# Set-up phase of a gated cross-attention and expert-FFN kernel: warm-up operand, PSUM bank assignment for context and bias transposes, and earlier start of the key product

A Trainium2 kernel in raw Bass, reviewed for correctness before it was run.

## The reference

~~~python
import numpy as np
import jax
import jax.numpy as jnp
def _softmax(x, axis=-1):
    return jax.nn.softmax(x, axis=axis)
def _gelu(x):
    return jax.nn.gelu(x, approximate=True)
def _silu(x):
    return jax.nn.silu(x)
def _sigmoid(x):
    return jax.nn.sigmoid(x)
def _layernorm(x, axis=-1, eps=1e-05):
    m = jnp.mean(x, axis=axis, keepdims=True)
    v = jnp.var(x, axis=axis, keepdims=True)
    return (x - m) / jnp.sqrt(v + eps)
def _scatter_add(tgt, idx, src, axis=0):
    return tgt.at[idx].add(src)
def _segment_sum(src, seg, n):
    return jax.ops.segment_sum(src, seg, n)
kernel_name = 'mk_flamingo_gated_d1_seqx_r4_7ca89f'
def setup_inputs(seed: int=0):
    np.random.seed(seed)
    _w = jnp.asarray
    def _rec_inputs():
        import jax
        import jax.numpy as jnp
        _rk = jax.random.key(seed)
        x = 7.22e-05 + 1 * jax.random.normal(jax.random.fold_in(_rk, 1), (1, 2048, 256), jnp.float32)
        _lenS = 2048 - jax.random.randint(jax.random.fold_in(_rk, 7), (1,), 0, max(1, 2048 // 4) + 1, jnp.int32)
        _lenS2 = 1601 - jax.random.randint(jax.random.fold_in(_rk, 8), (1,), 0, max(1, 1601 // 4) + 1, jnp.int32)
        _ctx_1024P = jax.random.normal(jax.random.fold_in(_rk, 11), (1, 16, 256), jnp.float32)
        _ctx_1024c = jax.random.dirichlet(jax.random.fold_in(_rk, 511), 0.3 * jnp.ones((16,), jnp.float32), (1, 1601))
        _ctx_1024t = jnp.einsum('bsk,bkd->bsd', _ctx_1024c, _ctx_1024P)
        _ctx_1024t = _ctx_1024t * jax.lax.rsqrt(jnp.mean(jnp.square(_ctx_1024t)) + 1e-12) * 0.953939
        ctx_1024 = 4.13588e-05 + 0.999923 * (_ctx_1024t + 0.3 * jax.random.normal(jax.random.fold_in(_rk, 611), (1, 1601, 256), jnp.float32))
        _g = jax.random.normal(jax.random.fold_in(_rk, 9001), (2, 1), jnp.float32)
        _g = jnp.sign(_g) * jnp.maximum(jnp.abs(_g), 1.0) + (_g == 0) * 1.0
        g_xattn = _g[0]
        g_ffn = _g[1]
        return (x, ctx_1024, g_xattn, g_ffn)
    x, ctx_1024, g_xattn, g_ffn = _rec_inputs()
    def _L0_xattn_setup():
        import jax, jax.numpy as jnp
        import numpy as np
        C = 256
        B, SQ, SKV = (4, 512, 512)
        key = jax.random.key(seed)
        ks = jax.random.split(key, 10)
        s = 1.0 / np.sqrt(C)
        return {'x': jax.random.normal(ks[0], (B, SQ, C), jnp.float32), 'content_embeddings': jax.random.normal(ks[1], (B, SKV, C), jnp.float32), 'Wq': jax.random.normal(ks[2], (C, C), jnp.float32) * s, 'bq': jnp.zeros((C,), jnp.float32), 'Wk': jax.random.normal(ks[3], (C, C), jnp.float32) * s, 'bk': jnp.zeros((C,), jnp.float32), 'Wv': jax.random.normal(ks[4], (C, C), jnp.float32) * s, 'bv': jnp.zeros((C,), jnp.float32), 'Wo': jax.random.normal(ks[5], (C, C), jnp.float32) * s, 'bo': jnp.zeros((C,), jnp.float32)}
    _L0_xattn_all = _L0_xattn_setup()
    _L0_xattn_in = {k: v for k, v in _L0_xattn_all.items() if k in ('Wq', 'bq', 'Wk', 'bk', 'Wv', 'bv', 'Wo', 'bo')}
    del _L0_xattn_all
    def _L0_ffn_setup():
        import jax, jax.numpy as jnp
        import numpy as np
        E = 8
        K = 2
        R = 64
        ALPHA = 128.0
        SCALING = ALPHA / R
        key = jax.random.key(seed)
        k0, k1, k2, k3 = jax.random.split(key, 4)
        B, S, D = (4, 1024, 256)
        x = jax.random.normal(k0, (B, S, D), jnp.float32)
        Wg = jax.random.normal(k1, (E, D), jnp.float32) * 0.02
        bg = jnp.zeros((E,), jnp.float32)
        W1 = jax.random.normal(k2, (E, R, D), jnp.float32) * (1.0 / np.sqrt(D))
        W2 = jax.random.normal(k3, (E, D, R), jnp.float32) * 0.02
        return {'x': x, 'Wg': Wg, 'bg': bg, 'W1': W1, 'W2': W2}
    _L0_ffn_all = _L0_ffn_setup()
    _L0_ffn_in = {k: v for k, v in _L0_ffn_all.items() if k in ('Wg', 'bg', 'W1', 'W2')}
    del _L0_ffn_all
    return {'x': x, 'ctx_1024': ctx_1024, 'g_xattn': g_xattn, 'g_ffn': g_ffn, 'L0_xattn_Wq': _L0_xattn_in['Wq'], 'L0_xattn_bq': _L0_xattn_in['bq'], 'L0_xattn_Wk': _L0_xattn_in['Wk'], 'L0_xattn_bk': _L0_xattn_in['bk'], 'L0_xattn_Wv': _L0_xattn_in['Wv'], 'L0_xattn_bv': _L0_xattn_in['bv'], 'L0_xattn_Wo': _L0_xattn_in['Wo'], 'L0_xattn_bo': _L0_xattn_in['bo'], 'L0_ffn_Wg': _L0_ffn_in['Wg'], 'L0_ffn_bg': _L0_ffn_in['bg'], 'L0_ffn_W1': _L0_ffn_in['W1'], 'L0_ffn_W2': _L0_ffn_in['W2']}
def reference(x, ctx_1024, g_xattn, g_ffn, L0_xattn_Wq, L0_xattn_bq, L0_xattn_Wk, L0_xattn_bk, L0_xattn_Wv, L0_xattn_bv, L0_xattn_Wo, L0_xattn_bo, L0_ffn_Wg, L0_ffn_bg, L0_ffn_W1, L0_ffn_W2):
    import jax
    import jax.numpy as jnp
    def _L0_xattn_ref(x, content_embeddings, Wq, bq, Wk, bk, Wv, bv, Wo, bo):
        import jax, jax.numpy as jnp
        import numpy as np
        C = 256
        B, SQ, SKV = (4, 512, 512)
        queries = x @ Wq.T + bq
        keys = content_embeddings @ Wk.T + bk
        values = content_embeddings @ Wv.T + bv
        scale = 1.0 / jnp.sqrt(jnp.asarray(C, x.dtype))
        scores = jnp.einsum('bqc,bkc->bqk', queries, keys) * scale
        attn = jax.nn.softmax(scores, axis=-1)
        attended = jnp.einsum('bqk,bkc->bqc', attn, values)
        out = x + attended
        return out @ Wo.T + bo
    def _L0_ffn_ref(x, Wg, bg, W1, W2):
        import jax, jax.numpy as jnp
        import numpy as np
        E = 8
        K = 2
        R = 64
        ALPHA = 128.0
        SCALING = ALPHA / R
        orig_shape = x.shape
        D = orig_shape[-1]
        xf = x.reshape(-1, D)
        logits = xf @ Wg.T + bg
        top_gates, top_idx = jax.lax.top_k(logits, K)
        top_gates = jax.nn.softmax(top_gates, axis=-1)
        h = jax.nn.gelu(jnp.einsum('nd,erd->enr', xf, W1), approximate=False)
        eout = SCALING * jnp.einsum('enr,edr->ned', h, W2)
        sel = jnp.take_along_axis(eout, top_idx[:, :, None], axis=1)
        out = jnp.sum(top_gates[:, :, None] * sel, axis=1)
        return out.reshape(orig_shape)
    x = x + jnp.tanh(g_xattn[0]) * _L0_xattn_ref(_layernorm(x, axis=-1), ctx_1024, L0_xattn_Wq, L0_xattn_bq, L0_xattn_Wk, L0_xattn_bk, L0_xattn_Wv, L0_xattn_bv, L0_xattn_Wo, L0_xattn_bo)
    x = x + jnp.tanh(g_ffn[0]) * _L0_ffn_ref(_layernorm(x, axis=-1), L0_ffn_Wg, L0_ffn_bg, L0_ffn_W1, L0_ffn_W2)
    return x
_drawn_inputs = setup_inputs
def setup_inputs(seed=0):
    import zlib
    import numpy as np
    out = dict(_drawn_inputs(seed))
    spreads = {'L0_xattn_bq': (0.0, 0.528),
     'L0_xattn_bk': (0.0, 0.8),
     'L0_xattn_bv': (0.0, 0.1),
     'L0_xattn_bo': (0.0, 0.1),
     'L0_ffn_bg': (0.0, 0.1)}
    factors = {}
    for name, (base, spread) in spreads.items():
        noise = np.random.default_rng([zlib.crc32(name.encode()), seed]).standard_normal(out[name].shape)
        drawn = base * np.exp(spread * noise) if base else spread * noise
        out[name] = jnp.asarray(drawn.astype(out[name].dtype))
    for name, factor in factors.items():
        out[name] = (out[name] * factor).astype(out[name].dtype)
    return out
~~~

## The kernel before

This version passed the check below.

Parts that the change does not touch are left out, as marked.

~~~python
from contextlib import ExitStack
import concourse.bass as bass
from concourse import mybir
ALU = mybir.AluOpType
ACT = mybir.ActivationFunctionType
AX_X = mybir.AxisListType.X
F32 = mybir.dt.float32
F32R = mybir.dt.float32r
U32 = mybir.dt.uint32
P = 128
EPS = 1e-5
LORA_SCALING = 2.0
def flamingo_layer(nc, x, ctx_1024, g_xattn, g_ffn, Wq, bq, Wk, bk, Wv, bv, Wo, bo, Wg, bg, W1, W2, out):
    SQ, D = x.shape[1], x.shape[2]
    KEYS = ctx_1024.shape[1]
    E, R, _ = W1.shape
    TILES = SQ // P
    DC = D // P
    FULL = KEYS // P
    REST = KEYS - FULL * P
    KT = FULL + 1
    KPAD = KEYS + KEYS % 2
    CH = 402
    CHUNKS = [(c * CH, min(CH, KPAD - c * CH)) for c in range(4)]
    GROUPS = [range(g * 4, min(g * 4 + 4, KT)) for g in range(4)]
    HALF = 2 * CH
    ER = E * R
    ET = ER // P
    UPW = ER // 2 + E // 2
    SCALE = float(D) ** -0.5
    WARM_UP = 7
    assert D == 2 * P and REST > 0 and CHUNKS[-1][0] + CHUNKS[-1][1] == KPAD and ER == 512
    assert TILES % 2 == 0 and TILES >= 8
    with ExitStack() as ctx:
        def sb(name, shape, dt=F32):
            return ctx.enter_context(nc.sbuf_tensor(name, shape, dt))
        def bank(name):
            return ctx.enter_context(nc.psum_tensor(name, [P, 512], F32))
        def sem(name):
            return ctx.enter_context(nc.semaphore(name))
        X = sb("X", [P, TILES * D])
        ident = sb("ident", [P, P])
        ctx_nat = sb("ctx_nat", [P, KT, D])
        ctxT_hi = sb("ctxT_hi", [P, DC, KPAD], F32R)
        ctxT_lo = sb("ctxT_lo", [P, DC, KPAD], F32R)
        wq = sb("wq", [P, DC, D + 1])
        wk = sb("wk", [P, DC, D])
        wv = sb("wv", [P, DC, D])
        wo = sb("wo", [P, DC, D])
        woT = sb("woT", [P, DC, D])
        woT_hi = sb("woT_hi", [P, DC, D], F32R)
        woT_lo = sb("woT_lo", [P, DC, D], F32R)
        wkq_hi = sb("wkq_hi", [P, DC, D], F32R)
        wkq_lo = sb("wkq_lo", [P, DC, D], F32R)
        wvo_hi = sb("wvo_hi", [P, DC, D], F32R)
        wvo_lo = sb("wvo_lo", [P, DC, D], F32R)
        KQ_hi = sb("KQ_hi", [P, DC, KPAD], F32R)
        KQ_lo = sb("KQ_lo", [P, DC, KPAD], F32R)
        VO_sum = sb("VO_sum", [P, 3, D])
        VO_hi = sb("VO_hi", [P, KT, D], F32R)
        VO_lo = sb("VO_lo", [P, KT, D], F32R)
# ... lines 62 to 67 left out
        ones_row = sb("ones_row", [1, P])
        small = sb("small", [P, 5])
        bqwk_row = sb("bqwk_row", [P, D])
        bqwk_used = sb("bqwk_used", [P, 2, D])
        kb_col = sb("kb_col", [P, KT])
# ... lines 73 to 110 left out
        w2T_lo = sb("w2T_lo", [P, ET, D], F32R)
        ctx_flat = ctx_nat[:].rearrange("p n d -> p (n d)")
        hid = ctx_flat[:, 0:2 * ER].rearrange("p (b e r) -> p b e r", b=2, e=E)
        zb = ctx_flat[:, 2 * ER:2 * ER + 2 * D].rearrange("p (b d) -> p b d", b=2)
        def reuse(w):
            flat, b = w[:].rearrange("p a k -> p (a k)"), 2 * ER
            return (flat[:, 0:b].rearrange("p (b a n) -> p b a n", b=2, a=ET),
                    flat[:, b:b + 2 * D].rearrange("p (b a n) -> p b a n", b=2, a=DC))
        hT_hi, zT_hi = reuse(ctxT_hi)
# ... lines 120 to 123 left out
        top_diff = sb("top_diff", [P, 2])
        top_tanh = sb("top_tanh", [P, 2])
        top_gate = sb("top_gate", [P, 2, 2])
        expert_no = sb("expert_no", [P, E])
        half_signs = sb("half_signs", [P, 2])
        halves = sb("halves", [P, 2])
        is_top = sb("is_top", [P, 2, 2, E])
        gate_two = sb("gate_two", [P, 2, 2, E])
        expert_gate = sb("expert_gate", [P, 2, E])
        S = [bank(f"S{c}") for c in range(4)]
        T = [bank(f"T{c}") for c in range(2)]
        A = bank("A")
        B = bank("B")
        ld = {n: sem("ld_" + n) for n in ("wkq", "bq", "bk", "ctx0", "ctx1", "ctx2", "wo", "wv", "bvo", "gates",
                                          "x0", "x1", "w1", "w2", "wg")}
        s_ident0 = sem("ident_zero"); s_ident = sem("ident_ready")
        s_const = sem("constants_ready")
        s_gate = sem("gate_tanh_ready"); s_fscale = sem("ffn_scale_ready")
        s_wide = sem("wide_biases_ready")
        s_wkq_mm = sem("wkq_product"); s_wkq_hi = sem("wkq_hi_ready"); s_wkq_lo = sem("wkq_lo_ready")
        s_small_mm = sem("small_products"); s_small = sem("small_ready")
        s_bqwk_mm = sem("bqwk_transposed"); s_bqwk = sem("bqwk_row_ready"); s_kbcol = sem("key_bias_column_ready")
        s_cT = sem("ctx_transposed"); s_cT_hi = sem("ctxT_hi_ready"); s_cT_lo = sem("ctxT_lo_ready")
        s_pad = sem("ctxT_pad_zero")
        s_kq_mm = sem("KQ_product"); s_kq_hi = sem("KQ_hi_ready"); s_kq_lo = sem("KQ_lo_ready")
        s_kb_mm = sem("key_bias_transposed"); s_kb = sem("key_bias_ready")
        s_woT_mm = sem("wo_transposed"); s_woT = sem("woT_ready"); s_woT_hi = sem("woT_hi_ready")
        s_woT_lo = sem("woT_lo_ready")
        s_wvo_mm = sem("wvo_product"); s_wvo_hi = sem("wvo_hi_ready"); s_wvo_lo = sem("wvo_lo_ready")
        s_vb_mm = sem("vo_bias_product"); s_vb = sem("vo_bias_ready")
        s_vo_mm = sem("VO_product"); s_vo_sum = sem("VO_sum_ready"); s_vo_hi = sem("VO_hi_ready")
        s_vo_lo = sem("VO_lo_ready")
        s_xbn = sem("x_bn_ready"); s_xmv = sem("x_mv_ready"); s_xve = sem("x_ve_ready")
        s_xpow = sem("x_rstd_ready"); s_xsh = sem("x_shift_ready")
        s_xn = sem("xn_ready"); s_xnT = sem("xn_transposed"); s_xnT_hi = sem("xnT_hi_ready")
        s_xnT_lo = sem("xnT_lo_ready")
        s_score = sem("scores_product"); s_biased = sem("scores_biased"); s_max = sem("row_max_ready")
# ... lines 161 to 173 left out
        s_idx = sem("top_idx_ready"); s_diff = sem("top_diff_ready"); s_ttanh = sem("top_tanh_ready")
        s_tgate = sem("top_gate_ready"); s_is = sem("is_top_ready"); s_two = sem("gate_two_ready")
        s_eg = sem("expert_gate_ready")
        s_gelu = sem("gelu_ready"); s_gated = sem("hidden_gated"); s_gated2 = sem("second_half_gated")
        s_hT = sem("hidden_transposed"); s_hT_hi = sem("hT_hi_ready"); s_hT_lo = sem("hT_lo_ready")
        s_down = sem("down_product"); s_final = sem("final_ready"); s_out = sem("out_stored")
        def f32(ap):
            return ap.bitcast(F32)
        def count(eng, value):
            return value if isinstance(value, int) else eng.compute_val(value)
        def tile_of(t):
            return X[:, bass.ds(t * D, D)]
        def projected(last):
            return (S[3] if last else A)[:, D:2 * D]
        def VO_bank(n):
            return (A, T[0], T[1])[n % 3]
        def key_rows(n):
            return P if n < FULL else REST
        def ctxT_part(dst, g):
            n = 2 * P if g < 6 else REST
            return (dst[:, :, g * 2 * P:g * 2 * P + n],
                    S[g % 4][:].rearrange("p (a k) -> p a k", a=2)[:, :, 0:n])
        def pT_part(dst, g):
            tiles = GROUPS[g]
            rows = key_rows(tiles[-1])
            n = len(tiles)
            return (rows, dst[0:rows, tiles[0]:tiles[0] + n, :].rearrange("p a d -> p (a d)"),
                    T[g % 2][0:rows, 0:n * P])
        def gated_half(t, h):
            half = slice(h * E // 2, (h + 1) * E // 2)
            units = hid[:, t % 2, half]
            return units, units, expert_gate[:, t % 2, half].unsqueeze(2).to_broadcast([P, E // 2, R])
        def wgT_part():
            return B[:, 0:DC * E].rearrange("p (a b n) -> p a b n", a=DC, b=2)
        block = ctx.enter_context(nc.Block())
        x_rows = x[0].rearrange("(p t) d -> p (t d)", t=TILES)
        out_rows = out[0].rearrange("(p t) d -> p (t d)", t=TILES)
        def column(v):
            return v.rearrange("(a p) -> p a", p=P)
        def row(v):
            return v.rearrange("(a d) -> a d", a=1)
        @block.sync
        def _(sp):
            full = ctx_1024[0, 0:FULL * P, :].rearrange("(p n) d -> p n d", n=FULL)
            third = FULL // 3
            for n in range(0, third, 2):
                sp.dma_start(ctx_nat[:, n:n + 2, :], full[:, n:n + 2, :]).then_inc(ld["ctx0"], 16)
            sp.dma_start(wk[:], Wk.rearrange("(a p) d -> p a d", p=P)).then_inc(ld["wkq"], 16)
            sp.dma_start(wq[:, :, 0:D], Wq.rearrange("(a p) d -> p a d", p=P)).then_inc(ld["wkq"], 16)
            sp.dma_start(ctx_nat[:, third:2 * third, :], full[:, third:2 * third, :]).then_inc(ld["ctx1"], 16)
            sp.dma_start(ctx_nat[:, 2 * third:FULL, :], full[:, 2 * third:FULL, :]).then_inc(ld["ctx2"], 16)
            sp.dma_start(ctx_nat[0:REST, FULL, :], ctx_1024[0, FULL * P:KEYS, :]).then_inc(ld["ctx2"], 16)
            sp.dma_start(wo[:], Wo.rearrange("(a p) d -> p a d", p=P)).then_inc(ld["wo"], 16)
            sp.dma_start(wv[:], Wv.rearrange("(a p) d -> p a d", p=P)).then_inc(ld["wv"], 16)
            n = TILES // 2 * D
            with nc.allow_non_contiguous_dma(reason="short vectors"):
# ... lines 230 to 232 left out
                for i, g in enumerate((g_xattn, g_ffn)):
                    sp.dma_start(gates[:, i:i + 1], row(g).to_broadcast([P, 1])).then_inc(ld["gates"], 16)
                sp.dma_start(X[:, n:2 * n], x_rows[:, n:2 * n]).then_inc(ld["x1"], 16)
                sp.dma_start(wg[:], Wg).then_inc(ld["wg"], 16)
                sp.dma_start(bg_wide[:], row(bg).to_broadcast([P, E])).then_inc(ld["wg"], 16)
            sp.dma_start(w1[:], W1.rearrange("e r d -> (e r) d").rearrange("(a p) d -> p a d", p=P)
                         ).then_inc(ld["w1"], 16)
# ... lines 240 to 250 left out
        def _(pool):
            pool.memset(ident[:], 0.0).then_inc(s_ident0, 1)
            pool.wait_ge(s_ident0, 1)
            pool.affine_select(out=ident[:], in_=ident[:], compare_op=ALU.not_equal, fill=1.0, base=0,
                               pattern=[[-1, P]], channel_multiplier=1).then_inc(s_ident, 1)
            pool.memset(minus_half[:], -0.5).then_inc(s_const, 1)
# ... lines 257 to 298 left out
            def z_moments(t0, t1):
                batch = 1 if t0 == 0 else 2
                mean, var = (z_all[:].rearrange("p (t k) -> p t k", k=2)[:, t0:t1, k] for k in (0, 1))
                pool.wait_ge(s_zall, t1)
# ... lines 303 to 315 left out
            def gate_hidden(t, par):
                pool.wait_ge(s_gelu, t + 1)
                pool.wait_ge(s_eg, t + 1)
                pool.tensor_tensor(hid[:, par], hid[:, par],
                                   expert_gate[:, par, :].unsqueeze(2).to_broadcast([P, E, R]),
                                   ALU.mult).then_inc(s_gated, 1)
            gate_hidden(0, 0)
# ... lines 323 to 325 left out
            z_moments(TILES - 2, TILES)
            gate_hidden(3, 1)
            with pool.Fori(4, TILES - 3, 2) as t:
                gate_hidden(t, 0)
                gate_hidden(t + 1, 1)
            for t in range(TILES - 2, TILES):
                pool.wait_ge(s_gelu, t + 1)
                pool.wait_ge(s_eg, t + 1)
                pool.tensor_tensor(*gated_half(t, 0), ALU.mult).then_inc(s_gated, 1)
        @block.tensor
        def _(pe):
            def three(dst, lhs_hi, lhs_lo, rhs_hi, rhs_lo, first, last):
                pe.matmul(dst, lhs_hi, rhs_hi, start=first, stop=False)
                pe.matmul(dst, lhs_hi, rhs_lo, start=False, stop=False)
                return pe.matmul(dst, lhs_lo, rhs_hi, start=False, stop=last)
            def transpose_ctx(g):
                piece, count_of = ((("ctx0", 32),) * 2 + (("ctx1", 16),) * 2 + (("ctx2", 32),) * 3)[g]
                pe.wait_ge(ld[piece], count_of)
                if g >= 4:
                    pe.wait_ge(s_cT_lo, g - 3)
                for jc in range(DC):
                    for n in [n for n in (2 * g, 2 * g + 1) if n < KT]:
                        k = key_rows(n)
                        at = jc * 2 * P + (n - 2 * g) * P
                        mm = pe.transpose(S[g % 4][:, at:at + k], ctx_nat[0:k, n, jc * P:(jc + 1) * P],
                                          ident[0:k, 0:k])
                mm.then_inc(s_cT, 1)
            pe.wait_ge(s_ident, 1)
            for _ in range(WARM_UP):
                pe.matmul(B[:, 0:P], ident[:], ident[:], start=True, stop=True)
            transpose_ctx(0)
            transpose_ctx(1)
            pe.wait_ge(ld["wkq"], 32)
            pe.wait_ge(ld["bq"], 16)
            for jc in range(DC):
                for cc in range(DC):
                    mm = pe.matmul(T[jc][:, 0:D + 1], wk[:, cc, jc * P:(jc + 1) * P], wq[:, cc, :],
                                   start=(cc == 0), stop=(cc == DC - 1))
                mm.then_inc(s_wkq_mm, 1)
            for g in range(2, 7):
                transpose_ctx(g)
            pe.wait_ge(ld["bk"], 16)
            pe.wait_ge(s_wide, 1)
            for i in range(DC + 1):
                for cc in range(DC):
                    w = wq[:, cc, i * P:(i + 1) * P] if i < DC else bq_wide[:, cc, :]
                    mm = pe.matmul(A[:, i:i + 1], w, bk_col[:, cc:cc + 1], start=(cc == 0), stop=(cc == DC - 1))
            mm.then_inc(s_small_mm, 1)
            pe.wait_ge(s_small, 2)
            for jc in range(DC):
                mm = pe.transpose(B[:, jc * P:(jc + 1) * P], small[:, 3 + jc:4 + jc].to_broadcast([P, P]), ident[:])
            mm.then_inc(s_bqwk_mm, 1)
            pe.wait_ge(ld["wo"], 16)
            pe.wait_ge(s_wkq_lo, 2)
            pe.wait_ge(s_small, 2)
            for cc in range(DC):
                for oc in range(DC):
                    mm = pe.transpose(T[0][:, cc * D + oc * P:cc * D + (oc + 1) * P],
                                      wo[:, oc, cc * P:(cc + 1) * P], ident[:])
            mm.then_inc(s_woT_mm, 1)
            pe.wait_ge(s_wkq_hi, 2)
            pe.wait_ge(s_cT_hi, 7)
            pe.wait_ge(s_cT_lo, 7)
            pe.wait_ge(s_pad, 2)
            for u in range(DC * 4):
                fc, (k0, kn) = u // 4, CHUNKS[u % 4]
                if u >= 4:
                    pe.wait_ge(s_kq_lo, u - 3)
                for jc in range(DC):
                    mm = three(S[u % 4][:, 0:kn], wkq_hi[:, jc, fc * P:(fc + 1) * P],
                               wkq_lo[:, jc, fc * P:(fc + 1) * P], ctxT_hi[:, jc, k0:k0 + kn],
                               ctxT_lo[:, jc, k0:k0 + kn], jc == 0, jc == DC - 1)
                mm.then_inc(s_kq_mm, 1)
            def transpose_xn(t, par):
                pe.wait_ge(s_xn, t + 1)
                if not isinstance(t, int) or t >= 1:
                    pe.wait_ge(s_xnT_lo, t)
                for dc in range(DC):
                    mm = pe.transpose(B[:, dc * P:(dc + 1) * P], xn[:, par, dc * P:(dc + 1) * P], ident[:])
                mm.then_inc(s_xnT, 1)
            pe.wait_ge(s_bqwk, 1)
            transpose_xn(0, 0)
            pe.wait_ge(s_woT, 1)
            pe.wait_ge(ld["wv"], 16)
            for jc in range(DC):
                for cc in range(DC):
                    mm = pe.matmul(T[1][:, jc * D:(jc + 1) * D], wv[:, cc, jc * P:(jc + 1) * P], woT[:, cc, :],
                                   start=(cc == 0), stop=(cc == DC - 1))
            mm.then_inc(s_wvo_mm, 1)
            pe.wait_ge(ld["bvo"], 32)
            pe.wait_ge(s_wide, 2)
            pe.wait_ge(s_const, E + 5)
            pe.wait_ge(s_small, 3)
            for cc in range(DC):
                pe.matmul(A[:, 0:D], bv_wide[:, cc, :], woT[:, cc, :], start=(cc == 0), stop=False)
            pe.matmul(A[:, 0:D], ones_row[:], bo_row[:], start=False, stop=True).then_inc(s_vb_mm, 1)
            for g in range(4):
                pe.wait_ge(s_kq_lo, 5 + g)
                for n in GROUPS[g]:
                    pe.wait_ge(s_kbcol, n + 1)
                    k, at = key_rows(n), (n % 4) * P
                    mm = pe.transpose(S[g][:, at:at + k], kb_col[0:k, n:n + 1].to_broadcast([k, P]), ident[0:k, 0:k])
                mm.then_inc(s_kb_mm, 1)
            def turn(t, par, g, first=False):
                if g < 2:
                    pe.wait_ge(s_exp, t * 2 + (g + 1))
                if first and g < 2:
                    pe.wait_ge(s_vo_sum, KT - 2 + g)
                if not (first and g < 2):
                    pe.wait_ge(s_pT_lo, t * 4 + (g - 1))
                for n in GROUPS[g]:
                    k, at = key_rows(n), (n % 4) * P
                    mm = pe.transpose(T[g % 2][0:k, at:at + P], probs[:, par, n * P:n * P + k], ident[:])
                mm.then_inc(s_pT, 1)
            def scores(t, par, first=False, turns=True):
                pe.wait_ge(s_xnT_hi, t + 1)
                pe.wait_ge(s_xnT_lo, t + 1)
                if isinstance(t, int) and t == 1:
                    pe.wait_ge(s_w1T_lo, 2)
                    pe.wait_ge(s_w2T_lo, 2)
                for c, (k0, kn) in enumerate(CHUNKS):
                    if first:
                        pe.wait_ge(s_kb, c + 1)
                    else:
                        pe.wait_ge(s_biased, t * 4 + (c - 3))
                    for dc in range(DC):
                        mm = three(S[c][:, 0:kn], xnT_hi[:, par, dc, :], xnT_lo[:, par, dc, :],
                                   KQ_hi[:, dc, k0:k0 + kn], KQ_lo[:, dc, k0:k0 + kn], dc == 0, dc == DC - 1)
                    mm.then_inc(s_score, 1)
                    if not first:
                        turn(t - 1, 1 - par, c, first=isinstance(t, int) and t == 1)
            def project(t, par, first=False, last=False):
                if first:
                    pe.wait_ge(s_vo_sum, KT)
                elif last:
                    pe.wait_ge(s_biased, TILES * 4)
                else:
                    pe.wait_ge(s_x1, t)
                for dc in range(DC):
# ... lines 465 to 468 left out
            def weigh(t, g):
# ... lines 470 to 475 left out
                if g == 3:
                    mm.then_inc(s_attn, 1)
            def attend(t, par, first=False, ahead=True):
                project(t, par, first)
                if first:
# ... lines 481 to 487 left out
            pe.wait_ge(s_kq_hi, 8)
            scores(0, 0, first=True)
            transpose_xn(1, 1)
            def transpose_w1():
                pe.wait_ge(ld["w1"], 16)
                pe.wait_ge(s_biased, 2)
                for dc in range(DC):
                    for et in range(ET):
                        mm = pe.transpose(S[dc][:, et * P:(et + 1) * P], w1[:, et, dc * P:(dc + 1) * P], ident[:])
                    mm.then_inc(s_w1T_mm, 1)
            def transpose_w2():
                pe.wait_ge(ld["w2"], 16 * DC)
                pe.wait_ge(s_biased, 4)
                for b in range(2):
                    for et in (2 * b, 2 * b + 1):
                        for dc in range(DC):
                            at = (et % 2) * D + dc * P
                            mm = pe.transpose(S[2 + b][:, at:at + P],
                                              w2[:, dc].rearrange("p e r -> p (e r)")[:, et * P:(et + 1) * P], ident[:])
# ... lines 507 to 541 left out
            def transpose_z(t, par, first=False):
                pe.wait_ge(s_z, t + 1)
                pe.wait_ge(s_xnT_lo, TILES) if first else pe.wait_ge(s_zT_lo, t)
                for dc in range(DC):
                    mm = pe.transpose(B[:, dc * P:(dc + 1) * P], zb[:, par, dc * P:(dc + 1) * P], ident[:])
# ... lines 547 to 578 left out
            weigh(last - 1, 2)
            transpose_z(0, 0, first=True)
            turn(last, 1, 1)
            weigh(last - 1, 3)
            turn(last, 1, 2)
            project(last, 1, last=True)
            turn(last, 1, 3)
            pe.wait_ge(s_w1T_hi, 2)
            pe.wait_ge(s_w1T_lo, 2)
            pe.wait_ge(s_wgT_hi, 1)
            up(0, 0, first=True)
            transpose_z(1, 1)
            pe.wait_ge(s_x1, last)
            weigh(last, 0)
            weigh(last, 1)
            pe.wait_ge(s_resid, TILES)
            up(1, 1, first=True)
            transpose_z(2, 0)
            weigh(last, 2)
            weigh(last, 3)
            transpose_hidden(0, 0, first=True)
            pe.wait_ge(s_w2T_hi, 2)
            pe.wait_ge(s_w2T_lo, 2)
            up(2, 0)
            transpose_z(3, 1)
            transpose_hidden(1, 1, first=True)
            down(0, 0, bank_free=(s_x1, TILES))
            up(3, 1)
# ... lines 607 to 628 left out
            for et in range(ET):
                mm = pe.transpose(T[et // 2][:, (et % 2) * P:(et % 2 + 1) * P], flat[:, et * P:(et + 1) * P], ident[:])
                if et % 2 == 1:
                    mm.then_inc(s_hT, 1)
# ... lines 633 to 643 left out
            mm.then_inc(s_down, 1)
        @block.scalar
        def _(act):
            with nc.allow_non_contiguous_dma(reason="short vectors"):
                act.dma_start(wq[:, :, D], column(bq)).then_inc(ld["bq"], 16)
                act.dma_start(bk_col[:], column(bk)).then_inc(ld["bk"], 16)
            act.preload_act_table(ACT.Exp)
            def ctx_high(g):
                act.wait_ge(s_cT, g + 1)
                act.activation(*ctxT_part(ctxT_hi, g), ACT.Copy).then_inc(s_cT_hi, 1)
            ctx_high(0)
            ctx_high(1)
            for jc in range(DC):
                act.wait_ge(s_wkq_mm, jc + 1)
                act.activation(wkq_hi[:, jc, :], T[jc][:, 0:D], ACT.Copy).then_inc(s_wkq_hi, 1)
            for g in range(2, 7):
                ctx_high(g)
            act.wait_ge(s_bqwk_mm, 1)
            act.activation(bqwk_row[:], B[:, 0:D], ACT.Copy).then_inc(s_bqwk, 1)
            act.wait_ge(s_woT_mm, 1)
            flat = lambda w: w[:].rearrange("p a d -> p (a d)")
            act.activation(flat(woT), T[0][:], ACT.Copy).then_inc(s_woT, 1)
            act.activation(flat(woT_hi), T[0][:], ACT.Copy).then_inc(s_woT_hi, 1)
            def normalize_x(t, par):
                act.wait_ge(s_xsh, t + 1)
                if not isinstance(t, int) or t >= 2:
                    act.wait_ge(s_xnT, t - 1)
                act.activation(xn[:, par, :], tile_of(t), ACT.Identity, bias=x_shift[:, par:par + 1],
                               scale=x_rstd[:, par:par + 1]).then_inc(s_xn, 1)
            def xnT_high(t, par):
                act.wait_ge(s_xnT, t + 1)
                act.activation(xnT_hi[:, par].rearrange("p a d -> p (a d)"), B[:, 0:D], ACT.Copy
                               ).then_inc(s_xnT_hi, 1)
            act.wait_ge(s_small, 3)
            for u in range(DC * 4):
                fc, (k0, kn) = u // 4, CHUNKS[u % 4]
                act.wait_ge(s_kq_mm, u + 1)
                act.activation(KQ_hi[:, fc, k0:k0 + kn], S[u % 4][:, 0:kn], ACT.Identity,
                               bias=small[:, fc:fc + 1]).then_inc(s_kq_hi, 1)
                if u == 5:
                    act.wait_ge(ld["x0"], 16)
# ... lines 685 to 687 left out
            act.wait_ge(s_wvo_mm, 1)
            act.activation(flat(wvo_hi), T[1][:], ACT.Copy).then_inc(s_wvo_hi, 1)
            act.wait_ge(s_vb_mm, 1)
            act.activation(vo_bias[:], A[:, 0:D], ACT.Copy).then_inc(s_vb, 1)
            for g in range(4):
                k0, k1 = g * 4 * P, min((g + 1) * 4 * P, KEYS)
                act.wait_ge(s_kb_mm, g + 1)
                act.activation(key_bias[:, k0:k1], S[g][:, 0:k1 - k0], ACT.Identity, bias=small[:, 2:3]
                               ).then_inc(s_kb, 1)
            act.wait_ge(ld["gates"], 32)
            act.activation(gate_tanh[:], gates[:], ACT.Tanh).then_inc(s_gate, 1)
            def exponentials(t, par, h):
                if h == 0:
                    act.wait_ge(s_ebias, t + 1)
                    if not isinstance(t, int) or t >= 2:
                        act.wait_ge(s_sum, t - 1)
                cut = slice(0, HALF) if h == 0 else slice(HALF, KEYS)
                act.activation(probs[:, par, cut], probs[:, par, cut], ACT.Exp, bias=exp_bias[:, par:par + 1],
                               scale=SCALE, accum_out=half_sum[:, par, h:h + 1]).then_inc(s_exp, 1)
            def pT_high(t, g):
                act.wait_ge(s_pT, t * 4 + (g + 1))
                rows, dst, src = pT_part(pT_hi, g)
                act.activation(dst, src, ACT.Copy).then_inc(s_pT_hi, 1)
            def w1T_high():
                for dc in range(DC):
                    act.wait_ge(s_w1T_mm, dc + 1)
                    act.activation(w1T_hi[:, dc, :, 0:ER // 2], S[dc][:].rearrange("p (b n) -> p b n", b=2), ACT.Copy
                                   ).then_inc(s_w1T_hi, 1)
            def w2T_high():
                for b in range(2):
                    act.wait_ge(s_w2T_mm, b + 1)
                    act.activation(w2T_hi[:, 2 * b:2 * b + 2, :].rearrange("p a d -> p (a d)"), S[2 + b][:],
                                   ACT.Copy).then_inc(s_w2T_hi, 1)
            def wgT_high():
                act.wait_ge(s_wgT_mm, 1)
                act.activation(w1T_hi[:, :, :, ER // 2:UPW], wgT_part(), ACT.Copy).then_inc(s_wgT_hi, 1)
            for n in range(KT):
                k = key_rows(n)
                act.wait_ge(s_vo_sum, n + 1)
                act.activation(VO_hi[0:k, n, :], VO_sum[0:k, n % 3, :], ACT.Copy).then_inc(s_vo_hi, 1)
                if n == 1:
                    xnT_high(1, 1)
# ... lines 730 to 738 left out
            def zT_high(t, par):
                act.wait_ge(s_zT, t + 1)
                act.activation(zT_hi[:, par].rearrange("p a d -> p (a d)"), B[:, 0:D], ACT.Copy
                               ).then_inc(s_zT_hi, 1)
            def step(t, par, ahead=True, two_ahead=True):
                pT_high(t, 0)
                if two_ahead:
# ... lines 746 to 783 left out
            def hT_high(t, par):
                act.wait_ge(s_hT, t + 1)
                act.activation(hT_hi[:, par].rearrange("p a d -> p (a d)"), T[par][:], ACT.Copy
                               ).then_inc(s_hT_hi, 1)
            def hT_high_half(h):
                act.wait_ge(s_hT, TILES + h)
                act.activation(hT_hi[:, 1, 2 * h:2 * h + 2, :].rearrange("p a d -> p (a d)"), T[h][:, 0:2 * P],
                               ACT.Copy).then_inc(s_hT_hi, 1)
            def step2(u, par, z1=True, hidden=True, z2=True):
                if z1:
                    zT_high(u + 1, 1 - par)
# ... lines 795 to 797 left out
                    normalize_z(u + 2, par)
                if hidden:
                    hT_high(u - 1, 1 - par)
            step2(0, 0, hidden=False)
            step2(1, 1)
            step2(2, 0)
            step2(3, 1)
            act.wait_ge(s_zsh, 2)
            with act.Fori(4, TILES - 3, 2) as u:
                step2(u, 0)
                step2(u + 1, 1)
            step2(TILES - 2, 0, z2=False)
            hT_high(TILES - 2, 0)
            step2(TILES - 1, 1, z1=False, hidden=False, z2=False)
            for h in range(2):
                hT_high_half(h)
        @block.vector
        def _(dve):
            dve.memset(f32(ctxT_hi[:, :, KEYS:KPAD]), 0.0).then_inc(s_pad, 1)
            dve.memset(f32(ctxT_lo[:, :, KEYS:KPAD]), 0.0).then_inc(s_pad, 1)
            dve.wait_ge(ld["bq"], 16)
            dve.tensor_copy(bq_wide[:], wq[:, :, D:D + 1].to_broadcast([P, DC, P])).then_inc(s_wide, 1)
            def ctx_low(g):
                dve.wait_ge(s_cT_hi, g + 1)
                dst, src = ctxT_part(ctxT_lo, g)
                dve.tensor_tensor(dst, src, f32(ctxT_part(ctxT_hi, g)[0]), ALU.subtract).then_inc(s_cT_lo, 1)
            ctx_low(0)
            ctx_low(1)
            for jc in range(DC):
                dve.wait_ge(s_wkq_hi, jc + 1)
                dve.tensor_copy(small[:, 3 + jc:4 + jc], T[jc][:, D:D + 1]).then_inc(s_small, 1)
                dve.tensor_tensor(wkq_lo[:, jc, :], T[jc][:, 0:D], f32(wkq_hi[:, jc, :]), ALU.subtract
                                  ).then_inc(s_wkq_lo, 1)
            for g in range(2, 7):
                ctx_low(g)
            dve.wait_ge(s_small_mm, 1)
            dve.tensor_copy(small[:, 0:3], A[:, 0:3]).then_inc(s_small, 1)
            def key_bias_column(n):
                k = key_rows(n)
                dve.wait_ge(s_bqwk, 1)
                if n >= 2:
                    dve.wait_ge(s_kbcol, n - 1)
                dve.tensor_tensor_reduce(
                    out=bqwk_used[0:k, n % 2, :], in0=ctx_nat[0:k, n, :], in1=bqwk_row[0:k, :], scale=1.0, scalar=0.0,
                    op0=ALU.mult, op1=ALU.add, accum_out=kb_col[0:k, n:n + 1]).then_inc(s_kbcol, 1)
            early = KT - DC * 4 - 2
            for n in range(early):
                key_bias_column(n)
            dve.wait_ge(ld["bvo"], 32)
            dve.tensor_copy(bv_wide[:], bv_col[:].unsqueeze(2).to_broadcast([P, DC, P])).then_inc(s_wide, 1)
            dve.wait_ge(s_small, 3)
            dve.wait_ge(s_woT_hi, 1)
            flat = lambda w: w[:].rearrange("p a d -> p (a d)")
# ... lines 851 to 864 left out
            for u in range(DC * 4):
                fc, (k0, kn) = u // 4, CHUNKS[u % 4]
                dve.wait_ge(s_kq_hi, u + 1)
                dve.scalar_tensor_tensor(out=KQ_lo[:, fc, k0:k0 + kn], in0=S[u % 4][:, 0:kn],
                                         scalar=small[:, fc:fc + 1], in1=f32(KQ_hi[:, fc, k0:k0 + kn]),
                                         op0=ALU.add, op1=ALU.subtract).then_inc(s_kq_lo, 1)
                key_bias_column(u + early)
# ... lines 872 to 880 left out
            def biased(t, par, c):
                if c == 0 and (not isinstance(t, int) or t >= 2):
                    dve.wait_ge(s_pT, t * 4 - 4)
                k0, kn = CHUNKS[c]
                n = min(kn, KEYS - k0)
                now = count(dve, t * 4 + (c + 1))
                dve.wait_ge(s_kb, 4)
                dve.wait_ge(s_score, now)
                dve.tensor_tensor_reduce(
                    out=probs[:, par, k0:k0 + n], in0=S[c][:, 0:n], in1=key_bias[:, k0:k0 + n], scale=1.0,
                    scalar=-3.0e38, op0=ALU.add, op1=ALU.max, accum_out=chunk_max[:, par, c:c + 1]
                ).then_inc(s_biased, 1)
            def maximum(t, par):
# ... lines 894 to 979 left out
            dve.wait_ge(ld["x1"], 16)
            def step(t, par, before=True, ahead=True, two_ahead=True, three_ahead=True):
                if before:
                    attention_out(t - 1)
# ... lines 984 to 1015 left out
            def route(t, par):
# ... lines 1017 to 1020 left out
                for b in range(2):
                    ins = dve.tensor_tensor(logits[:, par, b * n:(b + 1) * n], S[2 * par + b][:, ER // 2:UPW],
                                            bg_wide[:, b * n:(b + 1) * n], ALU.add)
                    ins.then_inc(s_logit2 if b == 0 else s_logit, 1)
                dve.wait_ge(ld["wg"], 32)
                dve.wait_ge(s_logit2, t + 1)
                dve.wait_ge(s_logit, t + 1)
                dve.max(top8[:, par, :], logits[:, par, :]).then_inc(s_top, 1)
                dve.wait_ge(ld["wg"], 32)
                dve.wait_ge(s_top, t + 1)
# ... lines 1031 to 1071 left out
            residual(last, last=True)
            def step2(u, par, z1=True, hidden=True, last=True):
                route(u, par)
                if z1:
# ... lines 1076 to 1115 left out
_INS = ["x", "ctx_1024", "g_xattn", "g_ffn", "L0_xattn_Wq", "L0_xattn_bq", "L0_xattn_Wk", "L0_xattn_bk",
        "L0_xattn_Wv", "L0_xattn_bv", "L0_xattn_Wo", "L0_xattn_bo", "L0_ffn_Wg", "L0_ffn_bg", "L0_ffn_W1",
        "L0_ffn_W2"]
def kernel(**inputs):
# ... lines 1120 to 1125 left out
    for name in _INS:
        a = _np.ascontiguousarray(inputs[name])
        arrays[f"in_{name}"] = a
        args.append(nc.dram_tensor(f"in_{name}", a.shape, _mybir.dt.from_np(a.dtype), kind="ExternalInput").ap())
    shape = tuple(inputs["x"].shape)
    args.append(nc.dram_tensor("out_0", shape, _mybir.dt.float32, kind="ExternalOutput").ap())
# ... lines 1132 to 1135 left out
~~~

## The change

The change shortens the start of the kernel. The tensor engine warms up on a VectorE-filled `warm` tile in bank `A`, so it no longer waits for the identity matrix. The seventh context group goes to bank `B`, which frees `S[2]` earlier. Each of the first four key-product chunks then waits for the context groups only up to the last one that it reads or that used its bank, and the `wo` transpose moves behind the first chunk. The bias-row transposes move from `B` to the upper half of `A`.

~~~diff
--- before.py
+++ after.py
@@ -27,9 +27,9 @@
     ER = E * R
     ET = ER // P
     UPW = ER // 2 + E // 2
     SCALE = float(D) ** -0.5
-    WARM_UP = 7
+    WARM_UP = 9
     assert D == 2 * P and REST > 0 and CHUNKS[-1][0] + CHUNKS[-1][1] == KPAD and ER == 512
     assert TILES % 2 == 0 and TILES >= 8
     with ExitStack() as ctx:
         def sb(name, shape, dt=F32):
@@ -39,8 +39,9 @@
         def sem(name):
             return ctx.enter_context(nc.semaphore(name))
         X = sb("X", [P, TILES * D])
         ident = sb("ident", [P, P])
+        warm = sb("warm", [P, P])
         ctx_nat = sb("ctx_nat", [P, KT, D])
         ctxT_hi = sb("ctxT_hi", [P, DC, KPAD], F32R)
         ctxT_lo = sb("ctxT_lo", [P, DC, KPAD], F32R)
         wq = sb("wq", [P, DC, D + 1])
@@ -138,8 +139,9 @@
                                           "x0", "x1", "w1", "w2", "wg")}
         s_ident0 = sem("ident_zero"); s_ident = sem("ident_ready")
         s_const = sem("constants_ready")
         s_gate = sem("gate_tanh_ready"); s_fscale = sem("ffn_scale_ready")
+        s_warm = sem("warm_up_operand_ready")
         s_wide = sem("wide_biases_ready")
         s_wkq_mm = sem("wkq_product"); s_wkq_hi = sem("wkq_hi_ready"); s_wkq_lo = sem("wkq_lo_ready")
         s_small_mm = sem("small_products"); s_small = sem("small_ready")
         s_bqwk_mm = sem("bqwk_transposed"); s_bqwk = sem("bqwk_row_ready"); s_kbcol = sem("key_bias_column_ready")
@@ -188,12 +190,14 @@
         def VO_bank(n):
             return (A, T[0], T[1])[n % 3]
         def key_rows(n):
             return P if n < FULL else REST
+        def ctx_bank(g):
+            return (*S, S[0], S[1], B)[g]
         def ctxT_part(dst, g):
             n = 2 * P if g < 6 else REST
             return (dst[:, :, g * 2 * P:g * 2 * P + n],
-                    S[g % 4][:].rearrange("p (a k) -> p a k", a=2)[:, :, 0:n])
+                    ctx_bank(g)[:].rearrange("p (a k) -> p a k", a=2)[:, :, 0:n])
         def pT_part(dst, g):
             tiles = GROUPS[g]
             rows = key_rows(tiles[-1])
             n = len(tiles)
@@ -340,20 +344,21 @@
                 return pe.matmul(dst, lhs_lo, rhs_hi, start=False, stop=last)
             def transpose_ctx(g):
                 piece, count_of = ((("ctx0", 32),) * 2 + (("ctx1", 16),) * 2 + (("ctx2", 32),) * 3)[g]
                 pe.wait_ge(ld[piece], count_of)
-                if g >= 4:
+                if g in (4, 5):
                     pe.wait_ge(s_cT_lo, g - 3)
                 for jc in range(DC):
                     for n in [n for n in (2 * g, 2 * g + 1) if n < KT]:
                         k = key_rows(n)
                         at = jc * 2 * P + (n - 2 * g) * P
-                        mm = pe.transpose(S[g % 4][:, at:at + k], ctx_nat[0:k, n, jc * P:(jc + 1) * P],
+                        mm = pe.transpose(ctx_bank(g)[:, at:at + k], ctx_nat[0:k, n, jc * P:(jc + 1) * P],
                                           ident[0:k, 0:k])
                 mm.then_inc(s_cT, 1)
+            pe.wait_ge(s_warm, 1)
+            for _ in range(WARM_UP):
+                pe.matmul(A[:, 0:P], warm[:], warm[:], start=True, stop=True)
             pe.wait_ge(s_ident, 1)
-            for _ in range(WARM_UP):
-                pe.matmul(B[:, 0:P], ident[:], ident[:], start=True, stop=True)
             transpose_ctx(0)
             transpose_ctx(1)
             pe.wait_ge(ld["wkq"], 32)
             pe.wait_ge(ld["bq"], 16)
@@ -372,39 +377,45 @@
                     mm = pe.matmul(A[:, i:i + 1], w, bk_col[:, cc:cc + 1], start=(cc == 0), stop=(cc == DC - 1))
             mm.then_inc(s_small_mm, 1)
             pe.wait_ge(s_small, 2)
             for jc in range(DC):
-                mm = pe.transpose(B[:, jc * P:(jc + 1) * P], small[:, 3 + jc:4 + jc].to_broadcast([P, P]), ident[:])
+                mm = pe.transpose(A[:, D + jc * P:D + (jc + 1) * P], small[:, 3 + jc:4 + jc].to_broadcast([P, P]), ident[:])
             mm.then_inc(s_bqwk_mm, 1)
-            pe.wait_ge(ld["wo"], 16)
+            def transpose_wo():
+                pe.wait_ge(ld["wo"], 16)
+                pe.wait_ge(s_wkq_lo, 2)
+                pe.wait_ge(s_small, 2)
+                for cc in range(DC):
+                    for oc in range(DC):
+                        mm = pe.transpose(T[0][:, cc * D + oc * P:cc * D + (oc + 1) * P],
+                                          wo[:, oc, cc * P:(cc + 1) * P], ident[:])
+                mm.then_inc(s_woT_mm, 1)
+            pe.wait_ge(s_wkq_hi, 2)
             pe.wait_ge(s_wkq_lo, 2)
-            pe.wait_ge(s_small, 2)
-            for cc in range(DC):
-                for oc in range(DC):
-                    mm = pe.transpose(T[0][:, cc * D + oc * P:cc * D + (oc + 1) * P],
-                                      wo[:, oc, cc * P:(cc + 1) * P], ident[:])
-            mm.then_inc(s_woT_mm, 1)
-            pe.wait_ge(s_wkq_hi, 2)
-            pe.wait_ge(s_cT_hi, 7)
-            pe.wait_ge(s_cT_lo, 7)
-            pe.wait_ge(s_pad, 2)
             for u in range(DC * 4):
                 fc, (k0, kn) = u // 4, CHUNKS[u % 4]
-                if u >= 4:
+                if u < 4:
+                    groups = -(-min(k0 + kn, KEYS) // (2 * P))
+                    pe.wait_ge(s_cT_hi, groups)
+                    pe.wait_ge(s_cT_lo, max(groups, (5, 6)[u] if u < 2 else 0))
+                else:
                     pe.wait_ge(s_kq_lo, u - 3)
+                if u == 3:
+                    pe.wait_ge(s_pad, 2)
                 for jc in range(DC):
                     mm = three(S[u % 4][:, 0:kn], wkq_hi[:, jc, fc * P:(fc + 1) * P],
                                wkq_lo[:, jc, fc * P:(fc + 1) * P], ctxT_hi[:, jc, k0:k0 + kn],
                                ctxT_lo[:, jc, k0:k0 + kn], jc == 0, jc == DC - 1)
                 mm.then_inc(s_kq_mm, 1)
+                if u == 0:
+                    transpose_wo()
             def transpose_xn(t, par):
                 pe.wait_ge(s_xn, t + 1)
                 if not isinstance(t, int) or t >= 1:
                     pe.wait_ge(s_xnT_lo, t)
                 for dc in range(DC):
                     mm = pe.transpose(B[:, dc * P:(dc + 1) * P], xn[:, par, dc * P:(dc + 1) * P], ident[:])
                 mm.then_inc(s_xnT, 1)
-            pe.wait_ge(s_bqwk, 1)
             transpose_xn(0, 0)
             pe.wait_ge(s_woT, 1)
             pe.wait_ge(ld["wv"], 16)
             for jc in range(DC):
@@ -415,8 +426,9 @@
             pe.wait_ge(ld["bvo"], 32)
             pe.wait_ge(s_wide, 2)
             pe.wait_ge(s_const, E + 5)
             pe.wait_ge(s_small, 3)
+            pe.wait_ge(s_bqwk, 1)
             for cc in range(DC):
                 pe.matmul(A[:, 0:D], bv_wide[:, cc, :], woT[:, cc, :], start=(cc == 0), stop=False)
             pe.matmul(A[:, 0:D], ones_row[:], bo_row[:], start=False, stop=True).then_inc(s_vb_mm, 1)
             for g in range(4):
@@ -658,9 +670,9 @@
                 act.activation(wkq_hi[:, jc, :], T[jc][:, 0:D], ACT.Copy).then_inc(s_wkq_hi, 1)
             for g in range(2, 7):
                 ctx_high(g)
             act.wait_ge(s_bqwk_mm, 1)
-            act.activation(bqwk_row[:], B[:, 0:D], ACT.Copy).then_inc(s_bqwk, 1)
+            act.activation(bqwk_row[:], A[:, D:2 * D], ACT.Copy).then_inc(s_bqwk, 1)
             act.wait_ge(s_woT_mm, 1)
             flat = lambda w: w[:].rearrange("p a d -> p (a d)")
             act.activation(flat(woT), T[0][:], ACT.Copy).then_inc(s_woT, 1)
             act.activation(flat(woT_hi), T[0][:], ACT.Copy).then_inc(s_woT_hi, 1)
@@ -812,8 +824,9 @@
             for h in range(2):
                 hT_high_half(h)
         @block.vector
         def _(dve):
+            dve.memset(warm[:], 1.0).then_inc(s_warm, 1)
             dve.memset(f32(ctxT_hi[:, :, KEYS:KPAD]), 0.0).then_inc(s_pad, 1)
             dve.memset(f32(ctxT_lo[:, :, KEYS:KPAD]), 0.0).then_inc(s_pad, 1)
             dve.wait_ge(ld["bq"], 16)
             dve.tensor_copy(bq_wide[:], wq[:, :, D:D + 1].to_broadcast([P, DC, P])).then_inc(s_wide, 1)
~~~

## The check

The check is the build for the chip, then a run in the instruction-level simulator with its race detector on. The run must end, and the outputs must be finite and agree with the reference within bounds. The ways it can end:

A. it passes
B. a data race: two accesses to the same memory (SBUF, PSUM or DRAM) that nothing orders, a PSUM bank conflict among them
C. a semaphore race: a wait that different increments can meet, or an increment or clear that is not ordered with a wait and can change what the wait sees
D. deadlock or hang: instructions wait on each other for ever, whether the build finds the cycle, the simulator stops, or the run times out
E. NaN or inf turns up in an output or on the way
F. wrong values: finite, but they differ from the reference by more than the check allows
G. a read of memory that was never written or still holds another tile's data, or an access out of bounds
H. the build refuses the kernel: no space, an operand or instruction that the hardware rules do not allow, or a check of the builder such as low-precision accumulation
I. the chip stops the program with an error

## The review, before the run

Sizes: KT = 13, REST = 65, KPAD = 1602. The chunks start at 0, 402, 804 and 1206, and there are seven context groups of up to 256 keys.

**Bank A (highest risk).** Three uses now meet in this bank.
- PE writes `A[:, i:i + 1]` for i = 0..2 and increments `s_small_mm`.
- DVE reads them back with `dve.tensor_copy(small[:, 0:3], A[:, 0:3])`, which is the third increment of `s_small`.
- PE then transposes into `A[:, D + jc * P:D + (jc + 1) * P]`. These writes used to go to `B`.

The only wait between the small products and these transposes is still `pe.wait_ge(s_small, 2)`. Increments 1 and 2 of `s_small` come from the copies of `T[jc][:, D:D + 1]`, before `ctx_low(2)` on DVE. They say nothing about the read of `A`. That read can only start after `s_small_mm`, which PE raises immediately before the transposes.

So a PE write and a DVE read of the same bank, on all 128 partitions, are unordered. The columns differ (0..2 against 256..511). The Trainium skill's PSUM page says that different columns of one bank and quadrant still collide.

Timing does not separate them safely. DVE still has `ctx_low(6)` to finish behind ACT's `ctx_high(6)`, so its copy lands near the two transposes. ACT's `bqwk_row` read of `A[:, D:2 * D]` waits only for `s_bqwk_mm`, so it is also unordered with the DVE read.

A wait for `s_small` at 3 would order both pairs. The later bias product into `A[:, 0:D]` does wait for 3, and for `s_bqwk`, but that is after the transposes.

Visible code elsewhere orders uses by whole bank. For example, the first `project` waits for `s_vo_sum` at KT before writing the upper half of `A`.

**Bank B.** Warm-up has left it, so group 6 needs no wait. Its readers are `ctx_high(6)` and `ctx_low(6)`. The next writer is `transpose_xn(0, 0)`, which follows u = 3's wait for `s_cT_lo` at 7. Safe without the old `s_bqwk` wait.

**Banks S in the key product.**
- u = 0 waits for lo 5, which covers groups 0 and 4 in `S[0]`.
- u = 1 waits for lo 6, which covers groups 1 and 5 in `S[1]`.
- u = 2 waits for lo 5, and `S[2]` now holds only group 2.
- u = 3 waits for lo 7, and `S[3]` holds only group 3.
- Groups 4 and 5 still wait for lo 1 and 2 before reusing `S[0]` and `S[1]`. Safe.

**Context data.** The needed groups are ceil(402/256) = 2, ceil(804/256) = 4, ceil(1206/256) = 5 and ceil(1601/256) = 7, exactly as waited for on `s_cT_hi`. Pad column 1601 is first read at u = 3, after `s_pad` reaches 2. Safe.

**Banks T.** `transpose_wo` waits for `s_wkq_lo` and `s_small` at 2, so `T[0]` is drained. ACT's woT copies follow `s_woT_mm` as before.

**Deadlock.** ACT runs all `ctx_high`, then bqwk, woT, then `KQ_hi`. PE runs u = 0, `transpose_wo`, u = 1..3, and at u = 4 waits for `s_kq_lo` at 1. DVE needs `s_woT_hi` before `KQ_lo`, and ACT supplies it without needing anything past u = 0. No cycle.

**Warm tile.** DVE writes all of it and `s_warm` gates PE. The products are finite, and columns 0..2 are later overwritten with `start`. It costs 512 bytes per partition. The visible tiles are large, so a small space risk remains.

**Numerics.** The operands and order of every product are unchanged.

The place that deserves the least trust is `pe.wait_ge(s_small, 2)` before the bias-row transposes into `A`.

Chances: A 18%, B 73%, C 2%, D 2%, E 0.5%, F 1%, G 1%, H 2%, I 0.5%.
Forecast: B.

## The result

The version failed with a data race.

~~~text
PsumBankConflict: PSUM bank conflict (core 0): DVE READ(A) and the earlier PE WRITE(A) both use PSUM bank 6, partitions 0-31, and nothing orders them: the earlier instruction is PE instruction #47 and engine DVE is only synchronized with PE instructions through #45. Two engines may not access one 2048-byte PSUM bank within the same 32-partition quadrant at the same time, reads included and whether or not their bytes overlap (here partitions 0-127 on PE and 0-127 on DVE): the bank is one single-ported RAM per partition and the hardware does not arbitrate. On trn2 the NEFF runs to completion and NRT reports TRAINIUM_NC_ERROR_TYPE_PSUM_COLLISION (NRT_EXEC_COMPLETED_WITH_ERR, code 1004), a colliding read can return corrupted data and a colliding Activation or DVE write is mostly dropped; measured for every pairing of a PE write, an Activation read or write and a DVE read or write in one block, clean across quadrants and across banks. Order the two with a semaphore wait, or put them on different banks. (neuron-cc's scheduler fences such pairs, in a pass concourse does not run; Tile serializes the accesses to each PSUM bank.)
Prior Instruction I-354 :  PE Matmult out=[dt.float32@A_set+384:[[512, 128], [1, 128]]] in=[dt.float32@ident_set:[[128, 128], [1, 128]], dt.float32@small_set+4:[[5, 128], [0, 128]]] start_tensor_calc=True stop_tensor_calc=True is_transpose=True tile_size=(128, 128) tile_position=(0, 0)  update:S[bqwk_transposed]++1
Current Instruction I-2048 : DVE TensorCopy wait:S[small_products]>=1 out=[dt.float32@small_set:[[5, 128], [1, 3]]] in=[dt.float32@A_set:[[512, 128], [1, 3]]]  update:S[small_ready]++1
~~~

## The repair

A later version passed the same check. Against the failing version:

~~~diff
--- before.py
+++ after.py
@@ -371,20 +371,21 @@
                 transpose_ctx(g)
             pe.wait_ge(ld["bk"], 16)
             pe.wait_ge(s_wide, 1)
             for i in range(DC + 1):
                 for cc in range(DC):
                     w = wq[:, cc, i * P:(i + 1) * P] if i < DC else bq_wide[:, cc, :]
                     mm = pe.matmul(A[:, i:i + 1], w, bk_col[:, cc:cc + 1], start=(cc == 0), stop=(cc == DC - 1))
             mm.then_inc(s_small_mm, 1)
             pe.wait_ge(s_small, 2)
+            pe.wait_ge(s_wkq_lo, 2)
             for jc in range(DC):
-                mm = pe.transpose(A[:, D + jc * P:D + (jc + 1) * P], small[:, 3 + jc:4 + jc].to_broadcast([P, P]), ident[:])
+                mm = pe.transpose(T[1][:, jc * P:(jc + 1) * P], small[:, 3 + jc:4 + jc].to_broadcast([P, P]), ident[:])
             mm.then_inc(s_bqwk_mm, 1)
             def transpose_wo():
                 pe.wait_ge(ld["wo"], 16)
                 pe.wait_ge(s_wkq_lo, 2)
                 pe.wait_ge(s_small, 2)
                 for cc in range(DC):
                     for oc in range(DC):
                         mm = pe.transpose(T[0][:, cc * D + oc * P:cc * D + (oc + 1) * P],
                                           wo[:, oc, cc * P:(cc + 1) * P], ident[:])
@@ -411,29 +412,29 @@
             def transpose_xn(t, par):
                 pe.wait_ge(s_xn, t + 1)
                 if not isinstance(t, int) or t >= 1:
                     pe.wait_ge(s_xnT_lo, t)
                 for dc in range(DC):
                     mm = pe.transpose(B[:, dc * P:(dc + 1) * P], xn[:, par, dc * P:(dc + 1) * P], ident[:])
                 mm.then_inc(s_xnT, 1)
             transpose_xn(0, 0)
             pe.wait_ge(s_woT, 1)
+            pe.wait_ge(s_bqwk, 1)
             pe.wait_ge(ld["wv"], 16)
             for jc in range(DC):
                 for cc in range(DC):
                     mm = pe.matmul(T[1][:, jc * D:(jc + 1) * D], wv[:, cc, jc * P:(jc + 1) * P], woT[:, cc, :],
                                    start=(cc == 0), stop=(cc == DC - 1))
             mm.then_inc(s_wvo_mm, 1)
             pe.wait_ge(ld["bvo"], 32)
             pe.wait_ge(s_wide, 2)
             pe.wait_ge(s_const, E + 5)
             pe.wait_ge(s_small, 3)
-            pe.wait_ge(s_bqwk, 1)
             for cc in range(DC):
                 pe.matmul(A[:, 0:D], bv_wide[:, cc, :], woT[:, cc, :], start=(cc == 0), stop=False)
             pe.matmul(A[:, 0:D], ones_row[:], bo_row[:], start=False, stop=True).then_inc(s_vb_mm, 1)
             for g in range(4):
                 pe.wait_ge(s_kq_lo, 5 + g)
                 for n in GROUPS[g]:
                     pe.wait_ge(s_kbcol, n + 1)
                     k, at = key_rows(n), (n % 4) * P
                     mm = pe.transpose(S[g][:, at:at + k], kb_col[0:k, n:n + 1].to_broadcast([k, P]), ident[0:k, 0:k])
@@ -665,19 +666,19 @@
                 act.activation(*ctxT_part(ctxT_hi, g), ACT.Copy).then_inc(s_cT_hi, 1)
             ctx_high(0)
             ctx_high(1)
             for jc in range(DC):
                 act.wait_ge(s_wkq_mm, jc + 1)
                 act.activation(wkq_hi[:, jc, :], T[jc][:, 0:D], ACT.Copy).then_inc(s_wkq_hi, 1)
             for g in range(2, 7):
                 ctx_high(g)
             act.wait_ge(s_bqwk_mm, 1)
-            act.activation(bqwk_row[:], A[:, D:2 * D], ACT.Copy).then_inc(s_bqwk, 1)
+            act.activation(bqwk_row[:], T[1][:, 0:D], ACT.Copy).then_inc(s_bqwk, 1)
             act.wait_ge(s_woT_mm, 1)
             flat = lambda w: w[:].rearrange("p a d -> p (a d)")
             act.activation(flat(woT), T[0][:], ACT.Copy).then_inc(s_woT, 1)
             act.activation(flat(woT_hi), T[0][:], ACT.Copy).then_inc(s_woT_hi, 1)
             def normalize_x(t, par):
                 act.wait_ge(s_xsh, t + 1)
                 if not isinstance(t, int) or t >= 2:
                     act.wait_ge(s_xnT, t - 1)
                 act.activation(xn[:, par, :], tile_of(t), ACT.Identity, bias=x_shift[:, par:par + 1],
~~~

## Which parts matter

Each of these was run through the same check:

- the repair without its part at lines 420 to 420 (from `pe.wait_ge(ld["wv"], 16)`) of the failing version: passed the check
- the repair without its part at lines 430 to 430 (from `pe.wait_ge(s_bqwk, 1)`) of the failing version: passed the check
- only the part of the repair at lines 380 to 381 (from `for jc in range(DC):`) of the failing version: read memory that it had not written, or went out of bounds ("RuntimeError: Attempt to read data for psum tensor A (id: 7) accessed memory that's uninitialized")
- the repair without its part at lines 674 to 674 (from `act.activation(bqwk_row[:], A[:, D:2 * D], ACT.Copy).then_inc(s_bqwk, `) of the failing version: read memory that it had not written, or went out of bounds ("RuntimeError: Attempt to read data for psum tensor A (id: 7) accessed memory that's uninitialized")
- only the part of the repair at lines 420 to 420 (from `pe.wait_ge(ld["wv"], 16)`) of the failing version: failed with a data race, as before
- only the part of the repair at lines 430 to 430 (from `pe.wait_ge(s_bqwk, 1)`) of the failing version: failed with a data race, as before

## Why

**The fault.** The bias-row transposes were moved from bank `B` into a bank that VectorE has yet to read. In code order on PE:

- The small products write `A[:, i:i + 1]` for i = 0..2, and the last one increments `s_small_mm`.
- PE then executes `pe.wait_ge(s_small, 2)`.
- PE then writes `A[:, D + jc * P:D + (jc + 1) * P]` for jc = 0 and 1.

On DVE the first two increments of `s_small` come from the copies of `T[jc][:, D:D + 1]`. They precede `ctx_low(2)` to `ctx_low(6)`. Only after those does DVE wait for `s_small_mm` and run `dve.tensor_copy(small[:, 0:3], A[:, 0:3])`, which is the third increment. A wait for 2 therefore says nothing about the read of `A`.

In the other direction, DVE's wait for `s_small_mm` covers only the small products, not the transposes behind them.

**The message, counted out.** Counting only the PE matmuls and transposes:

- warm-up: 9
- context groups 0 and 1: 8
- `wk`/`wq` product: 4
- groups 2 to 5: 16
- group 6: 2
- small products: 6

The last small product is number 45 and the two transposes are 46 and 47. This agrees with "only synchronized with PE instructions through #45" and "PE instruction #47". The printed offset `A_set+384` is D + P, the trip jc = 1. The columns are disjoint, but the rule goes by bank and quadrant.

In the version before, these transposes wrote `B`. PE's next write to `A` was the bias product, behind `pe.wait_ge(s_small, 3)`.

By the code, ACT's read of `A[:, D:2 * D]` and DVE's read of `A[:, 0:3]` are unordered as well. The tool's message names only one pair.

**The repair.** Two parts do the work.

- Lines 380 to 381 send the transposes to `T[1]`, behind a new `pe.wait_ge(s_wkq_lo, 2)`. The second increment of `s_wkq_lo` is DVE's subtraction that reads `T[1][:, 0:D]`. It follows the column copy on DVE and ACT's `wkq_hi` copy, so all earlier readers of `T[1]` are done.
- Line 674 makes ACT read `T[1][:, 0:D]`. Without it, or with lines 380 to 381 alone, the run stopped on an uninitialised read of `A`, because nothing had yet written its upper half.

This is a cure: the transposes leave `A`, and the bank they enter has been drained by a wait. The new `s_wkq_lo` wait was not tested apart from the move. By the code it is needed, since `s_small` at 2 is reached before that subtraction (not run).

**Lines that do not matter.** The `s_bqwk` wait inserted before line 420 can be left out, and the check still passed. PE already waits for `s_woT` there, and ACT's `woT` copy follows its `bqwk_row` copy in ACT's program order. Deleting the old `s_bqwk` wait at line 430 can also be left out. Either part alone left the race as before. Dropping both at once was not run.

**A smaller repair, not run.** Keep the transposes in `A` and wait for `s_small` at 3 instead of 2. By the code this orders both the PE write and ACT's later read behind DVE's read. PE would stall until `ctx_low(6)` and the copy are done.

## On a chip

It could do harm on a chip. The Trainium skill's PSUM page reports that a TensorE write overlapping a VectorE read in one bank and quadrant raises a collision error even at disjoint columns, and that the read mostly returns wrong data; here that could corrupt the biases in `small[:, 0:3]`. Whether the two instructions overlap in time on a real run is not shown.

## The review in hindsight

The review forecast B and named the pair the tool reported. The deciding step was to ask which instructions supply increments 1 and 2 of `s_small`: "Increments 1 and 2 of `s_small` come from the copies of `T[jc][:, D:D + 1]`". From that it followed that the old wait covers the column copies from `T` but not DVE's read of `A`. It then applied the bank-and-quadrant rule instead of stopping at the disjoint columns.

Its proposed wait for `s_small` at 3 is consistent with the code but was not run; the later version changed the bank instead. Its remark that DVE's copy "lands near the two transposes" is a guess about timing that the finding does not need, because the message turns on missing order. Its finding that dropping the `s_bqwk` wait before `transpose_xn` is safe is borne out by the repair, which leaves that wait out and passes.

## What to carry to other kernels

When a PSUM result moves to another bank, list every earlier reader of the new bank and check that a wait before the new write covers each one; the wait that sufficed for the old bank may stand for something else. For a counting semaphore, write down which instruction supplies each increment, since here 2 meant the column copies from `T` and 3 meant the read of `A`. Disjoint columns do not help: the Trainium skill's PSUM page says to guard by bank and quadrant. Move the reader together with the writer, for moving the write alone left ACT reading columns that had never been written.
